# A change to a kernel

A Trainium2 kernel in raw Bass. Each change is traced through the code before it is run; then its result is given, and at the end why.

## The inputs

From the reference program:

~~~python
kernel_name = 'mk_gnn_preln_d2_gnn_r64_27f813'
~~~

The reference program's inputs, by name, type and shape:

~~~text
x: float32 [256, 1024]
src: int32 [8448]
dst: int32 [8448]
edge_weight: float32 [8448]
L0_gnn_W_hh: float32 [2048, 1024]
L0_gnn_b_hh: float32 [1024]
L0_gnn_W_oo: float32 [2048, 1024]
L0_gnn_b_oo: float32 [1024]
L0_gnn_W_ho: float32 [2048, 1024]
L0_gnn_b_ho: float32 [1024]
L0_gnn_W_a: float32 [1024, 1]
L0_gnn_b_a: float32 [1]
L0_gnn_W_hn: float32 [2048, 1024]
L0_gnn_b_hn: float32 [1024]
L0_gnn_W_on: float32 [2048, 1024]
L0_gnn_b_on: float32 [1024]
L1_gnn_bias: float32 [1024]
~~~

## The kernel

This version passes the check below. Parts that the changes do not touch are left out, as marked.

~~~python
import concourse.bass as bass
from concourse import mybir
from contextlib import ExitStack
P = 128
N = 256
NT = N // P
D = 1024
KC = D // P
HALF = 512
E = 8448
ET = E // P
NH = 64
GT = 6
OO_TILES = 5
HO0 = 1 + OO_TILES
HO_TILES = ET - HO0
PAIRS = HO_TILES // (2 * GT)
VT = 2
UNITS = 10
WSLOTS = 4
STEP = WSLOTS
STEP0 = UNITS * KC - 2 * PAIRS * STEP
LAG = 3
RING = 3
EARLY = 2 * GT
SLOTS = 2 * GT
BIASES = 5
LOW0 = 32
EARLY_TILES = list(range(ET - GT, ET)) + list(range(GT))
NEG = -3.0e38
EPS = 1e-5
TAIL = (1, 0)
HH_AFTER = (4, 5, 6, 7)
CAST = 1056
def gnn_block(nc, x, edge_ids, dst_row, edge_w, weights, bias_rows, w_a, b_a, l1_bias, out):
    f32, f32r, bf16, i32 = mybir.dt.float32, mybir.dt.float32r, mybir.dt.bfloat16, mybir.dt.int32
    ALU = mybir.AluOpType
    ACT = mybir.ActivationFunctionType
    AX = mybir.AxisListType
    h_rows = nc.dram_tensor("h_rows", (N, D), f32, kind="Internal").ap()
    p_ho = nc.dram_tensor("p_ho", (N, D), f32, kind="Internal").ap()
    q_ho = nc.dram_tensor("q_ho", (N, D), f32, kind="Internal").ap()
    p_oo = nc.dram_tensor("p_oo", (N, D), f32, kind="Internal").ap()
    q_oo = nc.dram_tensor("q_oo", (N, D), f32, kind="Internal").ap()
    by_tile = lambda t: t.rearrange("(a p) d -> p a d", p=P)
    ctx = ExitStack()
    with ctx:
        sb = lambda name, shape, dt: ctx.enter_context(nc.sbuf_tensor(name, shape, dt))
        pb = lambda name, shape, dt: ctx.enter_context(nc.psum_tensor(name, shape, dt))
        sem = lambda name: ctx.enter_context(nc.semaphore(name))
        def shared(*makes):
            with ExitStack() as part:
                return [part.enter_context(nc.sbuf_tensor(*m)) for m in makes]
        _, hsh, hsl = shared(("t_low", [P, 2, NT, D], f32), ("hsh", [P, 2, KC, P], f32r),
                             ("hsl", [P, 2, KC, P], f32r))
        x1, AT, Wd, h2, h2T = shared(("x1", [P, NT, D], f32), ("AT", [P, NT, N], f32), ("Wd", [P, NT, N], f32),
                                     ("h2", [P, NT, N], f32), ("h2T", [P, NT, N], f32))
        T = sb("T", [P, 4, NT, D], f32)
        W = sb("W", [P, WSLOTS, D], f32)
        Wh = sb("Wh", [P, WSLOTS, D], f32r)
        Wl = sb("Wl", [P, WSLOTS, D], f32r)
        hTh = sb("hTh", [P, KC, N], f32r)
        hTl = sb("hTl", [P, KC, N], f32r)
        xs, h = shared(("xs", [P, NT, D], f32), ("h", [P, NT, D], f32))
        G = sb("G", [P, SLOTS, D], f32)
        wa = sb("wa", [P, D], f32)
        brep = sb("brep", [P, D], f32)
        biases = sb("biases", [LOW0 + 32, D], f32r)
        selr = sb("selr", [LOW0 + 32, BIASES, P], f32r)
        ids = sb("ids", [P, ET, 2], i32)
        idf = sb("idf", [P, ET, 2], f32)
        ewh = sb("ewh", [P, ET], f32r)
        ewl = sb("ewl", [P, ET], f32r)
        stage_p = sb("stage_p", [P, 2 * GT], i32)
        stage_q = sb("stage_q", [P, 2 * GT], i32)
        stage_h = sb("stage_h", [P, 2], i32)
        dstb = sb("dstb", [P, E], bf16)
        brow, sel, ew = shared(("brow", [LOW0 + 32, D], f32), ("sel", [LOW0 + 32, BIASES, P], f32),
                               ("ew", [P, ET], f32))
        eqT = sb("eqT", [P, 2, NT, GT * P], bf16)
        negm = sb("negm", [P, NT, GT * P], bf16)
        ident = sb("ident", [P, P], f32)
        iota = sb("iota", [P, N], f32)
        pid = sb("pid", [P, NT], f32)
        zero = sb("zero", [P, HALF], bf16)
# ... lines 86 to 100 left out
        ex = sb("ex", [P, 2, GT + NT], f32)
        exh = sb("exh", [P, 2, GT], f32r)
        exl = sb("exl", [P, 2, GT], f32r)
        ohd = sb("ohd", [P, RING, N], f32r)
        ohs = sb("ohs", [P, RING, N], bf16)
        R = sb("R", [P, RING, 4, N], f32r)
        A = sb("A", [P, NT, N], f32)
        den = sb("den", [P, NT], f32)
        psG = pb("psG", [P, 4, HALF], f32)
        psB = pb("psB", [P, 2, HALF], f32)
        psA = pb("psA", [P, NT, N], f32)
        psW = pb("psW", [P, NT, N], f32)
        psM = psB[:, 0, GT // 2 * P:GT // 2 * P + 3 * GT]
        rowsB = psB[:, :, 0:GT // 2 * P]
        hT_banks = [psB[:, 0, :], psB[:, 1, :], psA[:, :, :].rearrange("p c n -> p (c n)"),
                    psW[:, :, :].rearrange("p c n -> p (c n)")]
        s_x, s_ids, s_ew, s_wa, s_small, s_dstb = map(sem, ("x_in", "ids_in", "ew_in", "wa_in", "small_in", "dstb_in"))
        s_w = [sem(f"w_in{i}") for i in range(WSLOTS)]
        s_hi, s_lo, s_wused = sem("w_high_made"), sem("w_low_made"), sem("w_used")
        s_hTl, s_hsTl = sem("hT_low"), sem("hsT_low")
        s_ohs, s_prod = sem("src_onehot"), sem("src_products")
        s_lb = sem("l1_bias_in")
        s_const, s_pool = sem("const_made"), sem("pool_step")
        s_hst, s_hg = sem("h_stored"), [sem("hsrc_in"), sem("hdst_in")]
        s_tab = [sem("p_ho_stored"), sem("q_ho_stored"), sem("p_oo_stored"), sem("q_oo_stored")]
        s_gp = [sem(f"p_rows{i}") for i in range(SLOTS)]
        s_gq = [sem(f"q_rows{i}") for i in range(SLOTS)]
        s_claim = sem("slot_claimed")
        s_used = sem("rows_used")
        s_v = sem("vector_step")
        s_h, s_hT, s_hTc = sem("h_made"), sem("hT_made"), sem("hT_copied")
        s_hsT, s_hsTc = sem("hsT_made"), sem("hsT_copied")
        s_evac = sem("unit_copied")
# ... lines 134 to 137 left out
        s_oh, s_ohu = sem("onehot_ready"), sem("onehot_used")
        s_acc = sem("group_added")
# ... lines 140 to 149 left out
        def _(sp):
            for t in range(NT):
                sp.dma_start(xs[:, t, :], by_tile(x)[:, t, :]).then_inc(s_x, 16)
            sp.dma_start(ids[:, :, :], edge_ids).then_inc(s_ids, 16)
            def load(v, s):
                row = (v * WSLOTS + s) * P
                sp.dma_start(W[:, s, :], weights[bass.ds(row, P), :]).then_inc(s_w[s], 16)
            for s in range(WSLOTS):
                load(0, s)
            sp.dma_start(ew[:, :], edge_w).then_inc(s_ew, 16)
            sp.wait_ge(s_const, 1)
            for p0 in (0, LOW0):
                sp.dma_start(brow[p0:p0 + BIASES, :], bias_rows).then_inc(s_small, 16)
            sp.dma_start(bar[:, :], b_a.broadcast_to((P, 1))).then_inc(s_small, 16)
            for s in range(WSLOTS):
                sp.wait_ge(s_lo, s + 1)
                load(1, s)
            sp.dma_start(wa[:, :], w_a.broadcast_to((P, D))).then_inc(s_wa, 16)
            with sp.Fori(2, UNITS * KC // WSLOTS) as v:
                for s in range(WSLOTS):
                    sp.wait_ge(s_lo, v * WSLOTS + s + 1 - WSLOTS)
                    load(v, s)
            sp.dma_start(brep[:, :], l1_bias.broadcast_to((P, D))).then_inc(s_lb, 16)
            sp.wait_ge(s_tab[2], 16)
            sp.dma_start(x1[:, :, :], by_tile(x)).then_inc(s_xlo, 16)
            for n, t in enumerate(TAIL):
                sp.wait_ge(s_ylo, n + 1)
                sp.dma_start(by_tile(out)[:, t, N:D], x1[:, t, N:D]).then_inc(s_out, 16)
            for n, t in enumerate(TAIL):
                sp.wait_ge(s_o, n + 1)
                sp.dma_start(by_tile(out)[:, t, 0:N], x1[:, t, 0:N]).then_inc(s_out, 16)
            sp.wait_ge(s_out, 16 * 2 * NT)
        @block.gpsimd
        def _(pool):
            nc.gpsimd.memset(ident[:, :], 0.0).then_inc(s_pool, 1)
            nc.gpsimd.memset(sel[:, :, :], 0.0).then_inc(s_pool, 1)
            nc.gpsimd.memset(brow[:, :], 0.0).then_inc(s_pool, 1)
            nc.gpsimd.memset(zero[:, :], 0.0)
            nc.gpsimd.memset(epst[:, :], EPS)
# ... lines 189 to 192 left out
            nc.gpsimd.iota(pid[:, :], pattern=[[P, NT]], base=0, channel_multiplier=1,
                           allow_small_or_imprecise_dtypes=True)
            pool.wait_ge(s_pool, 3)
            nc.gpsimd.affine_select(out=ident[:, :], in_=ident[:, :], compare_op=ALU.not_equal, fill=1.0, base=0,
                                    pattern=[[-1, P]], channel_multiplier=1)
            nc.gpsimd.affine_select(out=sel[:, :, :], in_=sel[:, :, :], compare_op=ALU.not_equal, fill=1.0, base=0,
                                    pattern=[[-1, BIASES], [0, P]], channel_multiplier=1).then_inc(s_pool, 1)
            pool.wait_ge(s_pool, 4)
            nc.gpsimd.affine_select(out=sel[:, :, :], in_=sel[:, :, :], compare_op=ALU.not_equal, fill=1.0, base=-LOW0,
                                    pattern=[[-1, BIASES], [0, P]], channel_multiplier=1).then_inc(s_const, 1)
            pool.wait_ge(s_ids, 16)
            nc.gpsimd.tensor_copy(stage_h[:, :], ids[:, 0, :])
            nc.gpsimd.tensor_copy(stage_p[:, :], ids[:, HO0:HO0 + 2 * GT, 0])
            nc.gpsimd.tensor_copy(stage_q[:, :], ids[:, HO0:HO0 + 2 * GT, 1])
            nc.gpsimd.tensor_copy(idf[:, :, :], ids[:, :, :]).then_inc(s_pool, 1)
            pool.wait_ge(s_pool, 5)
            pool.wait_ge(s_hst, 16)
            for c in range(2):
                nc.gpsimd.indirect_dma_start(out=G[:, SLOTS - 2 + c, :], out_offset=None, in_=h_rows,
# ... lines 212 to 216 left out
            def p_rows(slot, table):
                nc.gpsimd.indirect_dma_start(out=G[:, slot, :], out_offset=None, in_=table,
                                             in_offset=bass.IndirectOffsetOnAxis(ap=stage_p[:, slot:slot + 1], axis=0)
                                             ).then_inc(s_gp[slot], 16)
            def q_rows(lap, slot, table):
                pool.wait_ge(s_gp[slot], 16 * (lap + 1))
                pool.sem_inc(s_claim, 1)
                nc.gpsimd.indirect_dma_start(out=G[:, slot, :], out_offset=None, in_=table,
                                             in_offset=bass.IndirectOffsetOnAxis(ap=stage_q[:, slot:slot + 1], axis=0),
                                             compute_op=ALU.add).then_inc(s_gq[slot], 16)
            def pair(i, first, last):
                n0 = SLOTS * i
                lag = SLOTS if first else LAG
                for j in range(SLOTS):
                    if not first:
                        pool.wait_ge(s_used, n0 + j + 1 - SLOTS)
                        pool.sem_inc(s_claim, 1)
                    elif j == 0:
                        pool.wait_ge(s_tab[0], 16)
                        pool.wait_ge(s_hT, 4)
                    elif j == SLOTS - 2:
                        pool.wait_ge(s_hsT, 4)
                    p_rows(j, p_ho)
                    if j == LAG - 1 and not first:
                        for k in range(SLOTS):
                            pool.wait_ge(s_gq[k], 16 * i)
                        pool.sem_inc(s_claim, 1)
                        nc.gpsimd.tensor_copy(stage_q[:, :], ids[:, bass.ds(HO0 + n0, SLOTS), 1]
                                              ).then_inc(s_pool, 1)
                        pool.wait_ge(s_pool, 5 + 2 * i)
                        pool.sem_inc(s_claim, 1)
                    if j >= lag:
                        q_rows(i, j - lag, q_ho)
                if first:
                    pool.wait_ge(s_tab[1], 16)
                for k in range(SLOTS - lag, SLOTS):
                    q_rows(i, k, q_ho)
                if not last:
                    nc.gpsimd.tensor_copy(stage_p[:, :], ids[:, bass.ds(HO0 + n0 + SLOTS, SLOTS), 0]
                                          ).then_inc(s_pool, 1)
                    pool.wait_ge(s_pool, 6 + 2 * i)
                    pool.sem_inc(s_claim, 1)
            pair(0, True, False)
            with pool.Fori(1, PAIRS - 1) as i:
                pair(i, False, False)
            pair(PAIRS - 1, False, True)
            nc.gpsimd.tensor_copy(stage_p[:, 0:OO_TILES], ids[:, 1:HO0, 0]).then_inc(s_pool, 1)
            for k in range(SLOTS):
                pool.wait_ge(s_gq[k], 16 * PAIRS)
            nc.gpsimd.tensor_copy(stage_q[:, 0:OO_TILES], ids[:, 1:HO0, 1]).then_inc(s_pool, 1)
            pool.wait_ge(s_pool, 5 + 2 * (PAIRS - 1) + 2)
            pool.wait_ge(s_tab[2], 16)
            pool.wait_ge(s_tab[3], 16)
            for j in range(OO_TILES):
                pool.wait_ge(s_used, HO_TILES + j + 1 - SLOTS)
                p_rows(j, p_oo)
            for j in range(OO_TILES):
                q_rows(PAIRS, j, q_oo)
        @block.scalar
        def _(act):
            act.wait_ge(s_var, NT)
            act.wait_ge(s_const, 1)
            nc.scalar.activation(sd[:, :], mv[:, :, 1], ACT.Sqrt, bias=epst[:, 0:1]).then_inc(s_sd, 1)
            for t in range(NT):
                act.wait_ge(s_nb, 1)
                nc.scalar.activation(h[:, t, :], xs[:, t, :], ACT.Relu, bias=nb[:, t:t + 1],
                                     scale=rs[:, t:t + 1]).then_inc(s_h, 1)
            act.wait_ge(s_h, NT)
            act.dma_start(by_tile(h_rows), h[:, :, :]).then_inc(s_hst, 16)
            def high(q, slot, lap, first=False):
                act.wait_ge(s_w[slot], 16 * (lap + 1))
                if not first:
                    act.wait_ge(s_wused, q - WSLOTS + 1)
                nc.scalar.copy(Wh[:, slot, :], W[:, slot, :]).then_inc(s_hi, 1)
            def highs(q0, q1):
                for q in range(q0, q1):
                    high(q, q % WSLOTS, q // WSLOTS, first=q < WSLOTS)
            def evac(u, banks):
                act.wait_ge(s_wused, KC * (u + 1))
                for dst, src in banks:
                    nc.scalar.copy(dst, src).then_inc(s_evac, 1)
            def banks_to(tile):
                return [(tile[:, b // 2, b % 2 * HALF:(b % 2 + 1) * HALF], psG[:, b, :]) for b in range(4)]
            def hs_high(r):
                act.wait_ge(s_hsT, r + 1)
                nc.scalar.copy(hsh[:, r // 2, 4 * (r % 2):4 * (r % 2) + 4, :],
                               psB[:, r % 2, :].rearrange("p (k e) -> p k e", e=P)).then_inc(s_hsTc, 1)
# ... lines 304 to 308 left out
            act.wait_ge(s_ew, 16)
            nc.scalar.copy(ewh[:, :], ew[:, :]).then_inc(s_ewh, 1)
            act.wait_ge(s_small, 48)
            nc.scalar.copy(biases[:, :], brow[:, :]).then_inc(s_bh, 1)
# ... lines 313 to 317 left out
            evac(0, banks_to(T[:, 0, :, :]))
            act.wait_ge(s_evac, 4)
            act.dma_start(by_tile(p_ho), T[:, 0, :, :]).then_inc(s_tab[0], 16)
            highs(KC + 4, 2 * KC + 3)
            evac(1, banks_to(T[:, 1, :, :]))
            act.wait_ge(s_evac, 8)
            act.dma_start(by_tile(q_ho), T[:, 1, :, :]).then_inc(s_tab[1], 16)
            def product(n, r, factors, q):
                act.wait_ge(s_ohs, n + 1)
                for i, val in enumerate(factors):
                    last = nc.scalar.activation(R[:, r, q + i, :], ohs[:, r, :], ACT.Copy, scale=val.bitcast(f32))
                last.then_inc(s_prod, 1)
            def products(g, par, tile0, k0, k1, early=False):
                for k in range(k0, k1):
                    factors = [exh[:, par, k:k + 1], exl[:, par, k:k + 1]]
                    if not early:
                        col = bass.ds(tile0 + k, 1)
                        factors += [ewh[:, col], ewl[:, col]]
                    product(EARLY + g * GT + k, k % RING, factors, 0)
            for i in range(EARLY):
                highs(2 * KC + 3 + i, 2 * KC + 4 + i)
                col = slice(EARLY_TILES[i], EARLY_TILES[i] + 1)
                product(i, i % RING, [ewh[:, col], ewl[:, col]], 2)
            highs(2 * KC + 3 + EARLY, 4 * KC + 4)
            def exps(g, par):
                act.wait_ge(s_ed, g + 1)
                nc.scalar.activation(ex[:, par, :], ed[:, par, :], ACT.Exp).then_inc(s_ex, 1)
            def step(g, par, tile0):
                q0, lap = STEP0 + g * STEP, g + STEP0 // STEP
                products(g, par, tile0, 0, 3)
                high(q0 + 2, 2, lap)
                products(g, par, tile0, 3, 4)
                high(q0 + 3, 3, lap)
                products(g, par, tile0, 4, 5)
                exps(g + 1, 1 - par)
                high(q0 + STEP, 0, lap + 1)
                products(g, par, tile0, 5, GT)
                high(q0 + STEP + 1, 1, lap + 1)
# ... lines 356 to 360 left out
            act.dma_start(by_tile(p_oo), T[:, 0, :, :]).then_inc(s_tab[2], 16)
            step(0, 0, HO0)
            step(1, 1, HO0 + GT)
            act.wait_ge(s_tab[1], 16)
            evac(5, banks_to(T[:, 1, :, :]))
            act.wait_ge(s_evac, 16)
            act.dma_start(by_tile(q_oo), T[:, 1, :, :]).then_inc(s_tab[3], 16)
            with act.Fori(1, 1 + VT) as j:
                for r in range(2):
                    step(2 * j + r, r, HO0 + (2 * j + r) * GT)
                act.wait_ge(s_wused, KC * (j + 6))
                for b in range(4):
                    nc.scalar.copy(T[:, bass.ds(j + 1, 1), b // 2, b % 2 * HALF:(b % 2 + 1) * HALF].rearrange("p a d -> p (a d)"),
                                   psG[:, b, :]).then_inc(s_evac, 1)
            for g in range(2 + 2 * VT, 2 * PAIRS - 1):
                step(g, g % 2, HO0 + g * GT)
            g, q = 2 * PAIRS - 1, UNITS * KC - STEP
            products(g, 1, 0, 0, 2, early=True)
            exps(g + 1, 0)
            products(g, 1, 0, 2, 3, early=True)
            highs(q + 2, q + 3)
            products(g, 1, 0, 3, 5, early=True)
            highs(q + 3, q + 4)
            products(g, 1, 0, 5, GT, early=True)
            nc.scalar.activation(warm[:, :], epst[:, :], ACT.Sqrt)
            products(g + 1, 0, 0, 0, GT, early=True)
            act.wait_ge(s_tab[3], 16)
            act.wait_ge(s_ohu, EARLY + GT * (2 * PAIRS + 1))
            nc.scalar.copy(Wd[:, :, :], psW[:, :, :]).then_inc(s_Wd, 1)
            for j in range(NT):
                act.wait_ge(s_AT, j + 1)
                nc.scalar.copy(AT[:, j, :], psB[:, j, 0:N]).then_inc(s_ATc, 1)
            for n, t in enumerate(TAIL):
                act.wait_ge(s_st2, n + 1)
                nc.scalar.activation(sd[:, t:t + 1], mv[:, t, 1:2], ACT.Sqrt, bias=epst[:, 0:1]).then_inc(s_sd2, 1)
                act.wait_ge(s_nb2, n + 1)
                nc.scalar.activation(h2[:, t, :], x1[:, t, 0:N], ACT.Relu, bias=nb[:, t:t + 1],
                                     scale=rs[:, t:t + 1]).then_inc(s_h2, 1)
                act.wait_ge(s_h2T, n + 1)
                nc.scalar.copy(h2T[:, :, t * P:(t + 1) * P], psB[:, t, 0:N].rearrange("p (j n) -> p j n", n=P)
                               ).then_inc(s_h2Tc, 1)
        @block.vector
        def _(dve):
            steps = [0]
            def chain(ins):
                steps[0] += 1
                ins.then_inc(s_v, 1)
                dve.wait_ge(s_v, steps[0])
            def norm(rows, t, var_sem):
                for b in range(2):
                    chain(nc.vector.bn_stats(st[:, t, b, :], rows[:, t, b * HALF:(b + 1) * HALF]))
                nc.vector.bn_aggr(mv[:, t, :], st[:, t, :, :].rearrange("p b s -> p (b s)")).then_inc(var_sem, 1)
# ... lines 413 to 419 left out
            def low(q, slot):
                dve.wait_ge(s_hi, q + 1)
                nc.vector.tensor_tensor(Wl[:, slot, :], W[:, slot, :], Wh[:, slot, :].bitcast(f32), ALU.subtract
                                        ).then_inc(s_lo, 1)
            def lows(q0, q1):
                for q in range(q0, q1):
                    low(q, q % WSLOTS)
            def onehots(n, r, tile, first=False):
                if not first:
                    dve.wait_ge(s_ohu, n + 1 - RING)
                nc.vector.tensor_scalar(ohs[:, r, :], iota[:, :], idf[:, bass.ds(tile, 1), 0], None, ALU.is_equal
                                        ).then_inc(s_ohs, 1)
                nc.vector.tensor_scalar(ohd[:, r, :], iota[:, :], idf[:, bass.ds(tile, 1), 1], None, ALU.is_equal
                                        ).then_inc(s_oh, 1)
            def onehot(g, tile0, k):
                onehots(EARLY + g * GT + k, k % RING, tile0 + k)
            for b in range(4):
# ... lines 437 to 459 left out
            CH = 13
            def rows(lap, par, k0, k1):
                for k in range(k0, k1):
                    slot = par * GT + k
                    dve.wait_ge(s_gq[slot], 16 * (lap + 1))
                    nc.vector.scalar_tensor_tensor(out=G[:, slot, :], in0=G[:, slot, :], scalar=0.0, in1=wa[:, :],
                                                   op0=ALU.max, op1=ALU.mult, accum_out=lg[:, par, k:k + 1]
                                                   ).then_inc(s_used, 1)
            def logits(g, par, n_used):
                dve.wait_ge(s_used, n_used)
                nc.vector.tensor_scalar(lg[:, par, :], lg[:, par, :], bar[:, 0:1], None, ALU.add).then_inc(s_lg, 1)
            def masks(g, par, base, tile0):
                for c in range(NT):
                    dsts = dstb[:, bass.ds(tile0 * P, GT * P)]
                    nc.vector.tensor_scalar(eqT[:, par, c, :], dsts, pid[:, c:c + 1], None, ALU.is_equal
                                            ).then_inc(s_ind, 1)
                    nc.vector.tensor_scalar(negm[:, c, :], dsts, pid[:, c:c + 1], NEG, ALU.not_equal, ALU.mult
                                            ).then_inc(s_v, 1)
            def post1(g, par, base, tile0=None):
                if tile0 is not None:
                    masks(g, par, base, tile0)
                dve.wait_ge(s_v, base + 2)
                dve.wait_ge(s_bc, g + 1)
                dve.sem_inc(s_rowsok, 1)
                for c in range(NT):
                    nc.vector.tensor_tensor_reduce(
                        out=negm[:, c, :].rearrange("p (a e) -> p a e", a=2), in0=rowsB,
                        in1=negm[:, c, :].rearrange("p (a e) -> p a e", a=2), scale=1.0,
                        scalar=mx[:, 1 - par, c:c + 1], op0=ALU.add, op1=ALU.max,
                        accum_out=mx[:, par, c:c + 1]).then_inc(s_v, 1)
                dve.wait_ge(s_v, base + 4)
                nc.vector.tensor_tensor(ed[:, par, GT:GT + NT], mx[:, 1 - par, :], mx[:, par, :], ALU.subtract
                                        ).then_inc(s_v, 1)
                nc.vector.tensor_copy(msp[:, :, 0], mx[:, par, :]).then_inc(s_v, 1)
                dve.wait_ge(s_v, base + 6)
                nc.vector.tensor_tensor(mres[:, 0, :], mx[:, par, :], msp[:, :, 0], ALU.subtract).then_inc(s_v, 1)
                dve.wait_ge(s_v, base + 7)
                nc.vector.tensor_copy(msp[:, :, 1], mres[:, 0, :]).then_inc(s_v, 1)
                dve.wait_ge(s_v, base + 8)
                nc.vector.tensor_tensor(mres[:, 1, :], mres[:, 0, :], msp[:, :, 1], ALU.subtract).then_inc(s_v, 1)
                dve.wait_ge(s_v, base + 9)
                nc.vector.tensor_copy(msp[:, :, 2], mres[:, 1, :]).then_inc(s_m, 1)
            def post2(g, par, base):
                dve.wait_ge(s_mg, g + 1)
                nc.vector.tensor_reduce(mg[:, :], psM.rearrange("p (t s) -> p t s", s=3), AX.X, ALU.add
                                        ).then_inc(s_v, 1)
                dve.wait_ge(s_v, base + 10)
                nc.vector.tensor_tensor(ed[:, par, 0:GT], lg[:, par, :], mg[:, :], ALU.subtract).then_inc(s_ed, 1)
            def post3(g, par, base):
                dve.wait_ge(s_ex, g + 1)
                nc.vector.tensor_copy(exh[:, par, :], ex[:, par, 0:GT]).then_inc(s_v, 1)
                dve.wait_ge(s_v, base + 11)
                nc.vector.tensor_tensor(exl[:, par, :], ex[:, par, 0:GT], exh[:, par, :].bitcast(f32), ALU.subtract
                                        ).then_inc(s_v, 1)
                dve.wait_ge(s_v, base + 12)
            def add(g, par, first=False, sums=False):
                dve.wait_ge(s_ohu, EARLY + GT * (g + 1))
                if not first:
                    dve.wait_ge(s_acc, g)
                for c in range(NT):
                    last = nc.vector.scalar_tensor_tensor(out=A[:, c, :], in0=A[:, c, :],
                                                          scalar=ex[:, par, GT + c:GT + c + 1], in1=psA[:, c, :],
                                                          op0=ALU.mult, op1=ALU.add,
                                                          **({"accum_out": den[:, c:c + 1]} if sums else {}))
                last.then_inc(s_acc, 1)
            base0 = steps[0]
            def vbase(g):
                return base0 + g * (CH - 1)
            def step(g, par, row, first=False, second=False):
                tile0 = HO0 + g * GT
                nxt, at = 1 - par, vbase(g + 1)
                lowered = lambda s: low(STEP0 + g * STEP + s, s)
                lowered(0)
                row(0)
                if not first:
                    add(g - 1, nxt, second)
                onehot(g, tile0, 0)
                post1(g + 1, nxt, at, tile0 + GT)
                onehot(g, tile0, 1)
                onehot(g, tile0, 2)
                lowered(1)
                row(1)
                onehot(g, tile0, 3)
                row(2)
                post2(g + 1, nxt, at)
                onehot(g, tile0, 4)
                row(3)
                onehot(g, tile0, 5)
                lowered(2)
                row(4)
                post3(g + 1, nxt, at)
                lowered(3)
                row(5)
            def loop_step(g, j, par, **more):
                step(g, par, lambda k: rows(j + 1, par, k, k + 1), **more)
                logits(g + 2, par, (g + 3) * GT)
            def hh_low(i):
                low(2 * KC + i, i % WSLOTS)
                if i < EARLY:
                    onehots(i, i % RING, EARLY_TILES[i], first=i < RING)
# ... lines 560 to 565 left out
            logits(0, 0, GT)
            dve.wait_ge(s_wused, KC * 4)
            nc.vector.scalar_tensor_tensor(out=psG[:, 0:2, :].rearrange("p b d -> p (b d)"),
                                           in0=psG[:, 0:2, :].rearrange("p b d -> p (b d)"), scalar=0.0,
# ... lines 570 to 591 left out
            loop_step(2 * j + 1, j, 1)
            g = 2 * PAIRS - 2
            def last_rows(k):
                if k == 0:
                    nc.vector.tensor_copy(lg[:, 0, 0:1], lg0[:, :]).then_inc(s_used, 1)
                    return
                dve.wait_ge(s_gq[k - 1], 16 * (PAIRS + 1))
                nc.vector.scalar_tensor_tensor(out=G[:, k - 1, :], in0=G[:, k - 1, :], scalar=0.0, in1=wa[:, :],
                                               op0=ALU.max, op1=ALU.mult, accum_out=lg[:, 0, k:k + 1]
                                               ).then_inc(s_used, 1)
            step(g, 0, last_rows)
            g += 1
            tile0, last, at = HO0 + g * GT, g + 1, vbase(g + 1)
            masks(last, 0, at, 0)
            logits(last, 0, HO_TILES + GT)
            lowered = lambda s: low(STEP0 + g * STEP + s, s)
            lowered(0)
            add(g - 1, 0)
            onehot(g, tile0, 0)
            onehot(g, tile0, 1)
            post1(last, 0, at)
            onehot(g, tile0, 2)
            post2(last, 0, at)
            lowered(1)
            onehot(g, tile0, 3)
            post3(last, 0, at)
            onehot(g, tile0, 4)
            lowered(2)
            onehot(g, tile0, 5)
            lowered(3)
            onehot(last, 0, 0)
            onehot(last, 0, 1)
            add(g, 1)
            for k in range(2, GT):
                onehot(last, 0, k)
            g = last
            add(g, 0, sums=True)
            steps[0] = vbase(g + 1)
            dve.wait_ge(s_acc, g + 1)
            chain(nc.vector.tensor_scalar(den[:, :], den[:, :], 0.5, None, ALU.max))
            chain(nc.vector.reciprocal(den[:, :], den[:, :]))
            for c in range(NT):
                nc.vector.tensor_scalar(A[:, c, :], A[:, c, :], den[:, c:c + 1], None, ALU.mult).then_inc(s_alpha, 1)
            dve.wait_ge(s_lb, 16)
            dve.wait_ge(s_xlo, 16)
            for n, t in enumerate(TAIL):
                for half in range(2):
                    cols = slice(half * HALF, (half + 1) * HALF)
                    dve.wait_ge(s_up, 2 * n + half + 1)
                    chain(nc.vector.scalar_tensor_tensor(out=x1[:, t, cols], in0=psG[:, 2 * t + half, :], scalar=0.0,
                                                         in1=x1[:, t, cols], op0=ALU.max, op1=ALU.add))
                    chain(nc.vector.bn_stats(st[:, t, half, :], x1[:, t, cols]))
                nc.vector.bn_aggr(mv[:, t, :], st[:, t, :, :].rearrange("p b s -> p (b s)")).then_inc(s_st2, 1)
# ... lines 645 to 648 left out
            for n, t in enumerate(TAIL):
                nc.vector.tensor_tensor(x1[:, t, N:D], x1[:, t, N:D], brep[:, N:D], ALU.add).then_inc(s_ylo, 1)
                dve.wait_ge(s_h2, n + 1)
                chain(nc.vector.tensor_tensor(x1[:, t, 0:N], x1[:, t, 0:N], brep[:, 0:N], ALU.add))
            for n, t in enumerate(TAIL):
                dve.wait_ge(s_y, n + 1)
                nc.vector.tensor_tensor(x1[:, t, 0:N], x1[:, t, 0:N], (psW, psA)[t][:, 0, :], ALU.add).then_inc(s_o, 1)
        @block.tensor
        def _(pe):
            pe.wait_ge(s_const, 1)
            pe.wait_ge(s_h, NT)
            for b in range(4):
                for q in range(4):
# ... lines 662 to 664 left out
            def free(bank, copied):
                if copied is not None:
                    pe.wait_ge(s_evac, copied + bank + 1)
            def chunk(q, k, tiles, opened=False, last=True, copied=None):
                pe.wait_ge(s_lo, q + 1)
                s = k % WSLOTS
                for high, low, rows, bank in tiles:
                    passes = ((high, Wh), (high, Wl), (low, Wh))
                    for n, (lhs, rhs) in enumerate(passes):
                        for half in range(2):
                            if k == 0 and n == 0:
                                free(bank + half, copied)
                            ins = nc.tensor.matmul(psG[rows, bank + half, :], lhs(k),
                                                   rhs[:, s, half * HALF:(half + 1) * HALF],
                                                   start=not opened and k == 0 and n == 0,
                                                   stop=last and k == KC - 1 and n == 2)
                ins.then_inc(s_wused, 1)
            def bias(row, tiles, copied=None):
                for _, _, rows, bank in tiles:
                    for half in range(2):
                        free(bank + half, copied)
                        nc.tensor.matmul(psG[rows, bank + half, :], selr[:, row, rows],
                                         biases[:, half * HALF:(half + 1) * HALF], start=True, stop=False)
            def node_tile(rows, t):
                cols = slice(t * P + rows.start, t * P + rows.stop)
                return (lambda k: hTh[:, k, cols], lambda k: hTl[:, k, cols], rows, 2 * t)
            nodes = [node_tile(slice(0, P), t) for t in range(NT)]
            for k in range(KC):
                if k % 2 == 0:
                    pe.wait_ge(s_hTl, k // 2 + 1)
                chunk(k, k, nodes)
                if k == 3:
                    pe.wait_ge(s_hTl, 4)
                    nc.tensor.matmul(psW[:, :, :].rearrange("p c n -> p (c n)"), zero[:, 0:P], zero[:, :],
                                     start=True, stop=False, skip_group_check=True)
                if k in HH_AFTER:
                    r = HH_AFTER.index(k)
                    if r % 2 == 0:
                        pe.wait_ge(s_hg[r // 2], 16)
                    if r >= 2:
                        pe.wait_ge(s_hsTl, r - 1)
                    for q in range(4):
                        kk = 4 * (r % 2) + q
                        last = nc.tensor.transpose(psB[:, r % 2, q * P:(q + 1) * P],
                                                   G[:, SLOTS - 2 + r // 2, kk * P:(kk + 1) * P], ident[:, :])
                    last.then_inc(s_hsT, 1)
            pe.wait_ge(s_bl, 1)
            pe.wait_ge(s_bh, 2)
            bias(0, nodes, copied=0)
            for k in range(KC):
                chunk(KC + k, k, nodes, opened=True)
            def place(n, r, parts):
                pe.wait_ge(s_oh, n + 1)
                pe.wait_ge(s_prod, n + 1)
                for c in range(NT):
                    for q in parts:
                        ins = nc.tensor.matmul((psA if q < 2 else psW)[:, c, :], ohd[:, r, c * P:(c + 1) * P],
                                               R[:, r, q, :], start=False, stop=False, skip_group_check=True)
                ins.then_inc(s_ohu, 1)
            pe.wait_ge(s_hsTl, 4)
            for c in range(2):
                ends = [(lambda k, c=c: hsh[:, c, k, :], lambda k, c=c: hsl[:, c, k, :], slice(0, P), 0)]
                if c == 0:
                    bias(1, ends, copied=4)
                for k in range(KC):
                    chunk((2 + c) * KC + k, k, ends, opened=True, last=c == 1)
                    i = c * KC + k
                    if i < EARLY:
                        place(i, i % RING, (2, 3))
            def spread(g, par):
                pe.wait_ge(s_lg, g + 1)
                for k in range(GT):
                    a, q = divmod(k, GT // 2)
                    last = nc.tensor.matmul(psB[:, a, q * P:(q + 1) * P],
                                            lg[:, par, k:k + 1].broadcast_to((P, P)), ident[:, :],
                                            start=True, stop=True)
                last.then_inc(s_bc, 1)
            def edge_max(g, par):
                pe.wait_ge(s_ind, (g + 1) * 2)
                pe.wait_ge(s_m, g + 1)
                for k in range(GT):
                    for c in range(NT):
                        last = nc.tensor.matmul(psM[:, 3 * k:3 * k + 3], eqT[:, par, c, k * P:(k + 1) * P],
                                                msp[:, c, :], start=c == 0, stop=c == NT - 1)
                last.then_inc(s_mg, 1)
            def sums(g, k0, k1, first=False, early=False):
                if k0 == 0:
                    if not first:
                        pe.wait_ge(s_acc, g)
                    nc.tensor.matmul(psA[:, :, :].rearrange("p c n -> p (c n)"), zero[:, 0:P], zero[:, :],
                                     start=True, stop=False, skip_group_check=True)
                for k in range(k0, k1):
                    place(EARLY + g * GT + k, k % RING, (0, 1) if early else (0, 1, 2, 3))
            def step(g, par, q, k0, tiles=nodes, row=None, copied=None, first=False):
                def chunks(n):
                    chunk(q + n, k0 + n, tiles, opened=row is not None, copied=copied if row is None else None)
                spread(g + 1, 1 - par)
                if row is not None and k0 == 0:
                    bias(row, tiles, copied)
                chunks(0)
                sums(g, 0, 3, first)
                edge_max(g + 1, 1 - par)
                chunks(1)
                sums(g, 3, GT)
                chunks(2)
                chunks(3)
            spread(0, 0)
            pe.wait_ge(s_hh, 1)
            for k in range(KC):
                chunk(4 * KC + k, k, nodes, copied=4)
                if k == 3:
                    edge_max(0, 0)
            copied = lambda j: 8 + 4 * j
            q = lambda g: STEP0 + g * STEP
            step(0, 0, q(0), 0, row=4, copied=copied(0), first=True)
            step(1, 1, q(1), STEP, row=4)
            with pe.Fori(1, 1 + VT) as j:
                step(2 * j, 0, q(2 * j), 0, copied=copied(j))
                step(2 * j + 1, 1, q(2 * j + 1), STEP)
            g = 2 + 2 * VT
            step(g, 0, q(g), 0, row=3, copied=copied(1 + VT))
            step(g + 1, 1, q(g + 1), STEP, row=3)
            heads = [node_tile(slice(0, NH), 0)]
            step(g + 2, 0, q(g + 2), 0, tiles=heads, row=2)
            g += 3
            spread(g + 1, 0)
            chunk(q(g), STEP, heads, opened=True)
            sums(g, 0, 1, early=True)
            edge_max(g + 1, 0)
            sums(g, 1, 3, early=True)
            chunk(q(g) + 1, STEP + 1, heads, opened=True)
            sums(g, 3, GT, early=True)
            chunk(q(g) + 2, STEP + 2, heads, opened=True)
            chunk(q(g) + 3, STEP + 3, heads, opened=True)
            sums(g + 1, 0, GT, early=True)
            for j in range(NT):
                for c in range(NT):
                    pe.wait_ge(s_alpha, c + 1)
                    last = nc.tensor.transpose(psB[:, j, c * P:(c + 1) * P], A[:, c, j * P:(j + 1) * P], ident[:, :])
                last.then_inc(s_AT, 1)
            pe.wait_ge(s_ATc, NT)
            pe.wait_ge(s_evac, 8 + 4 * 4)
            for t, parts in ((1, ((slice(0, P), 3),)), (0, ((slice(0, NH), 2), (slice(NH, P), 3)))):
                for half in range(2):
                    for rows, v in parts:
                        for j in range(NT):
                            last = nc.tensor.matmul(psG[rows, 2 * t + half, :],
                                                    AT[:, j, t * P + rows.start:t * P + rows.stop],
                                                    T[:, v, j, half * HALF:(half + 1) * HALF],
                                                    start=False, stop=j == NT - 1,
                                                    skip_group_check=True)
                    last.then_inc(s_up, 1)
            pe.wait_ge(s_Wd, 1)
            for n, t in enumerate(TAIL):
                pe.wait_ge(s_h2, n + 1)
                for j in range(NT):
                    last = nc.tensor.transpose(psB[:, t, j * P:(j + 1) * P], h2[:, t, j * P:(j + 1) * P], ident[:, :])
                last.then_inc(s_h2T, 1)
                pe.wait_ge(s_h2Tc, n + 1)
                for j in range(NT):
                    last = nc.tensor.matmul((psW, psA)[t][:, 0, :], h2T[:, j, t * P:(t + 1) * P], Wd[:, j, :],
                                            start=j == 0, stop=j == NT - 1)
                last.then_inc(s_y, 1)
def kernel(**inputs):
# ... lines 829 to 832 left out
    D_ = 1024
# ... lines 834 to 850 left out
    aps = [nc.dram_tensor(k, v.shape, mybir.dt.from_np(v.dtype), kind="ExternalInput").ap() for k, v in arrays.items()]
    out = nc.dram_tensor("out", a["x"].shape, mybir.dt.float32, kind="ExternalOutput").ap()
# ... lines 853 to 855 left out
~~~

## The check

Each version is built for the chip and then run in the instruction-level simulator with its race detector on. The run must end, and the outputs must be finite and agree with the reference within bounds. A version can fail by a data race, a semaphore race, a deadlock, NaN or inf, wrong values, a read of memory that it has not written, or a refusal by the build. The simulator fills memory that was never written with NaN and refuses most reads of bytes that still belong to an earlier tile.

## Change 1, to the kernel above

~~~diff
--- before.py
+++ after.py
@@ -26,6 +26,7 @@
 SLOTS = 2 * GT
 BIASES = 5
 LOW0 = 32
+END = EARLY + (2 * PAIRS - 1) * GT
 EARLY_TILES = list(range(ET - GT, ET)) + list(range(GT))
 NEG = -3.0e38
 EPS = 1e-5
@@ -62,6 +63,8 @@
         hTh = sb("hTh", [P, KC, N], f32r)
         hTl = sb("hTl", [P, KC, N], f32r)
         xs, h = shared(("xs", [P, NT, D], f32), ("h", [P, NT, D], f32))
+        _, ohs_end, ohd_end = shared(("g_low", [P, GT, D], f32), ("ohs_end", [P, EARLY, N], bf16),
+                                     ("ohd_end", [P, EARLY, N], f32r))
         G = sb("G", [P, SLOTS, D], f32)
         wa = sb("wa", [P, D], f32)
         brep = sb("brep", [P, D], f32)
@@ -110,6 +113,7 @@
         psB = pb("psB", [P, 2, HALF], f32)
         psA = pb("psA", [P, NT, N], f32)
         psW = pb("psW", [P, NT, N], f32)
+        end_place = lambda i, part: R[:, i % GT // 2, 2 * (i % 2) + part, :]
         psM = psB[:, 0, GT // 2 * P:GT // 2 * P + 3 * GT]
         rowsB = psB[:, :, 0:GT // 2 * P]
         hT_banks = [psB[:, 0, :], psB[:, 1, :], psA[:, :, :].rearrange("p c n -> p (c n)"),
@@ -118,6 +122,7 @@
         s_w = [sem(f"w_in{i}") for i in range(WSLOTS)]
         s_hi, s_lo, s_wused = sem("w_high_made"), sem("w_low_made"), sem("w_used")
         s_hTl, s_hsTl = sem("hT_low"), sem("hsT_low")
+        s_oh_end, s_exs = sem("end_onehots"), sem("exp_split")
         s_ohs, s_prod = sem("src_onehot"), sem("src_products")
         s_lb = sem("l1_bias_in")
         s_const, s_pool = sem("const_made"), sem("pool_step")
@@ -272,6 +277,11 @@
                 p_rows(j, p_oo)
             for j in range(OO_TILES):
                 q_rows(PAIRS, j, q_oo)
+            pool.wait_ge(s_used, HO_TILES)
+            for i, tile in enumerate(EARLY_TILES):
+                nc.gpsimd.tensor_scalar(ohs_end[:, i, :], iota[:, :], idf[:, tile, 0:1], None, ALU.is_equal)
+                nc.gpsimd.tensor_scalar(ohd_end[:, i, :], iota[:, :], idf[:, tile, 1:2], None, ALU.is_equal
+                                        ).then_inc(s_oh_end, 1)
         @block.scalar
         def _(act):
             act.wait_ge(s_var, NT)
@@ -327,13 +337,11 @@
                 for i, val in enumerate(factors):
                     last = nc.scalar.activation(R[:, r, q + i, :], ohs[:, r, :], ACT.Copy, scale=val.bitcast(f32))
                 last.then_inc(s_prod, 1)
-            def products(g, par, tile0, k0, k1, early=False):
+            def products(g, par, tile0, k0, k1):
                 for k in range(k0, k1):
-                    factors = [exh[:, par, k:k + 1], exl[:, par, k:k + 1]]
-                    if not early:
-                        col = bass.ds(tile0 + k, 1)
-                        factors += [ewh[:, col], ewl[:, col]]
-                    product(EARLY + g * GT + k, k % RING, factors, 0)
+                    col = bass.ds(tile0 + k, 1)
+                    product(EARLY + g * GT + k, k % RING,
+                            [exh[:, par, k:k + 1], exl[:, par, k:k + 1], ewh[:, col], ewl[:, col]], 0)
             for i in range(EARLY):
                 highs(2 * KC + 3 + i, 2 * KC + 4 + i)
                 col = slice(EARLY_TILES[i], EARLY_TILES[i] + 1)
@@ -374,16 +382,26 @@
                                    psG[:, b, :]).then_inc(s_evac, 1)
             for g in range(2 + 2 * VT, 2 * PAIRS - 1):
                 step(g, g % 2, HO0 + g * GT)
-            g, q = 2 * PAIRS - 1, UNITS * KC - STEP
-            products(g, 1, 0, 0, 2, early=True)
-            exps(g + 1, 0)
-            products(g, 1, 0, 2, 3, early=True)
+            q = UNITS * KC - STEP
+            def end_product(i):
+                act.wait_ge(s_oh_end, i + 1)
+                if i % GT == 0:
+                    act.wait_ge(s_exs, 2 * PAIRS + i // GT)
+                act.wait_ge(s_ohu, END + i - GT + 1 if i >= GT else END - RING + i // 2 + 1)
+                for part, val in enumerate((exh, exl)):
+                    last = nc.scalar.activation(end_place(i, part), ohs_end[:, i, :], ACT.Copy,
+                                                scale=val[:, 1 - i // GT, i % GT:i % GT + 1].bitcast(f32))
+                last.then_inc(s_prod, 1)
+            for i in range(3):
+                end_product(i)
             highs(q + 2, q + 3)
-            products(g, 1, 0, 3, 5, early=True)
+            for i in range(3, GT):
+                end_product(i)
+            exps(2 * PAIRS, 0)
             highs(q + 3, q + 4)
-            products(g, 1, 0, 5, GT, early=True)
+            for i in range(GT, 2 * GT):
+                end_product(i)
             nc.scalar.activation(warm[:, :], epst[:, :], ACT.Sqrt)
-            products(g + 1, 0, 0, 0, GT, early=True)
             act.wait_ge(s_tab[3], 16)
             act.wait_ge(s_ohu, EARLY + GT * (2 * PAIRS + 1))
             nc.scalar.copy(Wd[:, :, :], psW[:, :, :]).then_inc(s_Wd, 1)
@@ -512,6 +530,7 @@
                 nc.vector.tensor_tensor(exl[:, par, :], ex[:, par, 0:GT], exh[:, par, :].bitcast(f32), ALU.subtract
                                         ).then_inc(s_v, 1)
                 dve.wait_ge(s_v, base + 12)
+                dve.sem_inc(s_exs, 1)
             def add(g, par, first=False, sums=False):
                 dve.wait_ge(s_ohu, EARLY + GT * (g + 1))
                 if not first:
@@ -601,29 +620,19 @@
                                                ).then_inc(s_used, 1)
             step(g, 0, last_rows)
             g += 1
-            tile0, last, at = HO0 + g * GT, g + 1, vbase(g + 1)
+            last, at = g + 1, vbase(g + 1)
+            add(g - 1, 0)
+            logits(last, 0, HO_TILES + GT)
             masks(last, 0, at, 0)
-            logits(last, 0, HO_TILES + GT)
             lowered = lambda s: low(STEP0 + g * STEP + s, s)
             lowered(0)
-            add(g - 1, 0)
-            onehot(g, tile0, 0)
-            onehot(g, tile0, 1)
             post1(last, 0, at)
-            onehot(g, tile0, 2)
             post2(last, 0, at)
             lowered(1)
-            onehot(g, tile0, 3)
             post3(last, 0, at)
-            onehot(g, tile0, 4)
             lowered(2)
-            onehot(g, tile0, 5)
             lowered(3)
-            onehot(last, 0, 0)
-            onehot(last, 0, 1)
             add(g, 1)
-            for k in range(2, GT):
-                onehot(last, 0, k)
             g = last
             add(g, 0, sums=True)
             steps[0] = vbase(g + 1)
@@ -747,26 +756,36 @@
                         last = nc.tensor.matmul(psM[:, 3 * k:3 * k + 3], eqT[:, par, c, k * P:(k + 1) * P],
                                                 msp[:, c, :], start=c == 0, stop=c == NT - 1)
                 last.then_inc(s_mg, 1)
-            def sums(g, k0, k1, first=False, early=False):
-                if k0 == 0:
-                    if not first:
-                        pe.wait_ge(s_acc, g)
-                    nc.tensor.matmul(psA[:, :, :].rearrange("p c n -> p (c n)"), zero[:, 0:P], zero[:, :],
-                                     start=True, stop=False, skip_group_check=True)
+            def clear(g, first=False):
+                if not first:
+                    pe.wait_ge(s_acc, g)
+                nc.tensor.matmul(psA[:, :, :].rearrange("p c n -> p (c n)"), zero[:, 0:P], zero[:, :],
+                                 start=True, stop=False, skip_group_check=True)
+            def sums(g, k0, k1):
                 for k in range(k0, k1):
-                    place(EARLY + g * GT + k, k % RING, (0, 1) if early else (0, 1, 2, 3))
+                    place(EARLY + g * GT + k, k % RING, (0, 1, 2, 3))
+            def end_sums(i0, i1):
+                for i in range(i0, i1):
+                    pe.wait_ge(s_oh_end, i + 1)
+                    pe.wait_ge(s_prod, END + i + 1)
+                    for c in range(NT):
+                        for part in range(2):
+                            ins = nc.tensor.matmul(psA[:, c, :], ohd_end[:, i, c * P:(c + 1) * P], end_place(i, part),
+                                                   start=False, stop=False, skip_group_check=True)
+                    ins.then_inc(s_ohu, 1)
             def step(g, par, q, k0, tiles=nodes, row=None, copied=None, first=False):
                 def chunks(n):
                     chunk(q + n, k0 + n, tiles, opened=row is not None, copied=copied if row is None else None)
-                spread(g + 1, 1 - par)
                 if row is not None and k0 == 0:
                     bias(row, tiles, copied)
                 chunks(0)
-                sums(g, 0, 3, first)
+                clear(g, first)
+                sums(g, 0, 3)
                 edge_max(g + 1, 1 - par)
                 chunks(1)
                 sums(g, 3, GT)
                 chunks(2)
+                spread(g + 2, par)
                 chunks(3)
             spread(0, 0)
             pe.wait_ge(s_hh, 1)
@@ -774,6 +793,7 @@
                 chunk(4 * KC + k, k, nodes, copied=4)
                 if k == 3:
                     edge_max(0, 0)
+            spread(1, 1)
             copied = lambda j: 8 + 4 * j
             q = lambda g: STEP0 + g * STEP
             step(0, 0, q(0), 0, row=4, copied=copied(0), first=True)
@@ -787,16 +807,14 @@
             heads = [node_tile(slice(0, NH), 0)]
             step(g + 2, 0, q(g + 2), 0, tiles=heads, row=2)
             g += 3
-            spread(g + 1, 0)
+            clear(g)
+            end_sums(0, GT)
             chunk(q(g), STEP, heads, opened=True)
-            sums(g, 0, 1, early=True)
             edge_max(g + 1, 0)
-            sums(g, 1, 3, early=True)
-            chunk(q(g) + 1, STEP + 1, heads, opened=True)
-            sums(g, 3, GT, early=True)
-            chunk(q(g) + 2, STEP + 2, heads, opened=True)
-            chunk(q(g) + 3, STEP + 3, heads, opened=True)
-            sums(g + 1, 0, GT, early=True)
+            for n in range(1, STEP):
+                chunk(q(g) + n, STEP + n, heads, opened=True)
+            clear(g + 1)
+            end_sums(GT, 2 * GT)
             for j in range(NT):
                 for c in range(NT):
                     pe.wait_ge(s_alpha, c + 1)
~~~

### Trace

1. The hunks, in order.
 - Constant `END`: 12 + 9*6 = 66.
 - `ohs_end`, `ohd_end`: a freed overlay ahead of `G`.
 - `end_place`: slots inside `R`.
 - Semaphores `s_oh_end`, `s_exs`.
 - Pool: 24 `tensor_scalar` after `s_used >= 60`.
 - ACT: `products` loses `early`; `end_product` covers groups 9 and 10; `exps(10)` and the last `highs` move.
 - DVE: `post3` increments `s_exs`; the tail loses its one-hots, and `add(8)` and `logits(10)` move forward.
 - PE: `clear` is split from `sums`; `end_sums` is new; `spread(g+2)` sits before `chunks(3)`; `spread(1, 1)` stands before the steps; the tail is reordered.

2. Constants. ET=66, HO0=6, HO_TILES=60, PAIRS=5, EARLY=12, RING=3, STEP0=40. Groups 0..8 use `place`, so `s_ohu` and `s_prod` reach 12+54=66=END. The end adds 12, giving 78. ACT's wait for `Wd` is 12+6*11=78, and `add(9)` and `add(10)` wait for 72 and 78. These agree.

3. Where do the new tensors lie? `shared` releases its part, so `g_low` starts where `G` starts, by the same construction that puts `xs, h` under `G`. `g_low` takes 6*4096=24576 bytes, `ohs_end` 12*256*2=6144 (24576..30720), `ohd_end` 12*256*4=12288 (30720..43008). Those bytes are `G` slots 6..10. Does another user remain? Group 9 uses slots 6..11 on its last lap, and the OO rows use slots 0..4, below byte 20480. Groups 0..9 give 60 row increments, the 60th being group 9's slot 11. Pool waits `s_used, HO_TILES`, after DVE's in-place writes there. The gathers into those slots were awaited through `s_gq` by DVE and by Pool itself. The early PE reads of slots 10 and 11 precede `s_hsT` 4, on which Pool waited. The overlay is free.

4. Are the Pool operands legal and written? `iota` and `idf` are SBUF, and `idf[:, tile, 0:1]` is [P,1]. `idf` was copied by Pool and awaited at `s_pool` 5. Each Q7 core reads only its own partitions here, so the cross-core hazard in the Trainium skill's GPSIMD Engine Reference does not arise. The fill of `iota` lies in left-out lines; the printed DVE one-hots already read it. No operand is PSUM. Outputs are bf16 and f32r, the same types the DVE form wrote; the values 0 and 1 are exact. The Trainium skill does not say more about f32r output on this engine, so a small build risk remains. `ohs_end` has no increment of its own, but `ohd_end` follows it on the same queue over the same partitions and carries one. The skill's GPSIMD page has each core start instruction N+1 after finishing its share of N, and the increment needs all eight cores.

5. Tiles and factors. i=0: tile 60, group 9, par 1, k 0. i=5: tile 65. i=6: tile 0, group 10, par 0. i=11: tile 5. `val[:, 1 - i // GT, i % GT]` picks par 1, then par 0. Parts 2 and 3 of these tiles were placed in `psW` early, so only parts 0 and 1 are due. Matches.

6. Is `R` free when overwritten? i=0,1 use slot 0 (q 0,1 and 2,3); the last reader is place n=63, finished at 64; the wait is 66-3+0+1=64. i=2,3: 65. i=4,5: 66. i=6 uses i=0's place and waits 67, which is `end_sums` item 0; i=11 waits 72, item 5. Closed by `act.wait_ge(s_ohu, ...)`.

7. Is `exh` complete? `post3(g)` brings `s_exs` to g+1, provided group 0 also runs `post3` (its call is in left-out lines). i=0 waits 10, after `post3(9)` in DVE step 8; i=6 waits 11, after `post3(10)`. The increment follows `dve.wait_ge(s_v, base + 12)`, which covers `exl`. `post3(10)` overwrites `exh[:,0]` after `s_ex` 11, which ACT signals after its group 8 products.

8. `exps(10,0)` overwrites `ex[:,0]`. `add(8)` and `post3(8)` read it. The wait `s_ed >= 11` comes from `post2(10)`, later on the FIFO DVE queue than `add(8)`. Ordered.

9. Does moved `spread(g+2)` collide in `psB`? It overwrites `rowsB`, read by `post1(g+1)`, and shares bank 0 with `psM`, read by `post2(g+1)`. Its `start=True` also clears the bank's bits, per the skill's PSUM page. It waits `s_lg >= g+3`, signalled by `logits(g+2)` at the end of DVE step g, after both readers. For g=8, `logits(10)` follows all of step 8, including `post2(9)`. The next read, `post1(g+2)`, waits `s_bc`. `spread(1,1)` stays at its former queue position. No bank conflict.

10. Can the earlier spread deadlock? PE in step g waits on DVE's end of step g before chunk 40+4g+3. DVE needs one-hots up to k=5, hence `s_ohu` from n-3, which lies in `sums`, earlier on PE. `lowered(3)` needs `high(q0+3)`, which waits `s_wused >= q0`, the previous step. ACT's `high(q0+5)` needs chunk q0+1, before the spread. `post2` needs `edge_max(g+1)`, also before. Rows need Pool: row 5 of group 2i needs `p_rows(8)`, with `s_used >= 12i-3`, met a step earlier. Middle trip g=4: `s_lg` 7, nothing later than chunk 58 is required. DVE's step 0 call is left out; printed `step` fits.

11. Tail, PE against the rest. `spread(10)` in step 8 waits `s_lg` 11. DVE does `add(8)` (`s_ohu` 66, already placed by PE; `s_acc` 8), then `logits(10)` with `s_used` 60+6=66. PE finishes chunk 75, `clear(9)` sees `s_acc` 9, and `end_sums(0,6)` needs `s_prod` 67..72. ACT gives 67..69, then `high(78)` needs `s_wused` 75, met; then 70..72. Chunk 76 needs `low(76)`, fed by `high(76)` in ACT step 8.

12. Continuing: `edge_max(10)` needs `post1(10)` via `s_m`; DVE reaches it after `masks` and `low(76)`. `post2(10)` then gives `s_ed` 11, ACT's `exps(10)` gives `s_ex` 11, and `post3(10)` gives `s_exs` 11. `high(79)` needs `s_wused` 76, met. Chunks 77..79 follow DVE's lows. `add(9)` needs 72, met, and gives `s_acc` 10 for `clear(10)`. Items 6..11 lead to 78 and `add(10)`. No cycle.

13. Removed blocks. The DVE one-hots for groups 9 and 10 went, with their `s_ohu` waits; no remaining wait needs `s_oh` or `s_ohs` beyond 66. `masks(10,0)` overwrites `eqT[:,0]`, last read by `edge_max(8)`, covered by `s_mg` 9 in `post2(8)`. Its two `s_v` increments keep their place before `post1`, so the base counts hold.

14. Weighing. No fault follows from the printed lines. The riskiest access is the Pool write over `G` slots 6..10, closed by `pool.wait_ge(s_used, HO_TILES)`; next is the advanced spread, closed by `pe.wait_ge(s_lg, g + 1)`. Left-out lines and the f32r output on Pool leave some doubt. The forecast is that the version passes.

Verdict before the run: it passes the check (chance of passing: 84 in 100).

### Result

The version passed the check.

## Why change 1 passed

A near version failed with a data race:

~~~text
RaceCondition: Single-core race (core 0)
READ(exh) without proper synchronization with prior op WRITE(exh) which is DVE instruction #496, but this READ is only synchronized with DVE instructions through #492.
Prior Instruction I-2518 : DVE TensorCopy wait:S[exp_out]>=10 out=[dt.float32r@exh_set+6:[[12, 128], [1, 6]]] in=[dt.float32@ex_set+8:[[16, 128], [1, 6]]]  update:S[vector_step]++1
Current Instruction I-1446 : ACT Activation wait:S[onehot_used]>=64 out=[dt.float32r@R_set:[[3072, 128], [1, 256]]] in=[dt.bfloat16@ohs_end_set:[[3072, 128], [1, 256]], 0, dt.float32@exh_set+6:[[12, 128], [1, 1]], 0] func=ActivationFunctionType.Copy 
~~~

From that version to this one:

~~~diff
--- before.py
+++ after.py
@@ -123,5 +123,5 @@
         s_hi, s_lo, s_wused = sem("w_high_made"), sem("w_low_made"), sem("w_used")
         s_hTl, s_hsTl = sem("hT_low"), sem("hsT_low")
-        s_oh_end = sem("end_onehots")
+        s_oh_end, s_exs = sem("end_onehots"), sem("exp_split")
         s_ohs, s_prod = sem("src_onehot"), sem("src_products")
         s_lb = sem("l1_bias_in")
@@ -386,4 +386,6 @@
             def end_product(i):
                 act.wait_ge(s_oh_end, i + 1)
+                if i % GT == 0:
+                    act.wait_ge(s_exs, 2 * PAIRS + i // GT)
                 act.wait_ge(s_ohu, END + i - GT + 1 if i >= GT else END - RING + i // 2 + 1)
                 for part, val in enumerate((exh, exl)):
@@ -529,4 +531,5 @@
                                         ).then_inc(s_v, 1)
                 dve.wait_ge(s_v, base + 12)
+                dve.sem_inc(s_exs, 1)
             def add(g, par, first=False, sums=False):
                 dve.wait_ge(s_ohu, EARLY + GT * (g + 1))
~~~

The weak place was ACT's first read of `exh` for group 9.

Before the change, `product` waited `s_ohs`. For group 9 that meant `onehot(g, tile0, 0)`, which DVE issued after `post3(9)` and its `dve.wait_ge(s_v, base + 12)`. The one-hot wait therefore also ordered the split exponentials. With these one-hots on Pool, `s_oh_end` covers DVE only up to the 60th `s_used` increment, for which Pool waits; that is the last row of DVE step 7, before `post3(9)` in step 8.

The near version had only `s_oh_end` and `s_ohu >= 64` there. The latter follows place 63, whose one-hots DVE makes before `post3(9)`. ACT's own earlier `s_ohs` waits reach at most the one-hot of group 8, k 5, which is also before `post3(9)`. The message agrees: the read of `exh_set+6` (par 1, k 0), with `wait:S[onehot_used]>=64`, is synchronized through DVE #492, while the `TensorCopy` into `exh` is #496.

Here `dve.sem_inc(s_exs, 1)` stands after `dve.wait_ge(s_v, base + 12)`, so both `exh` and `exl` are complete. `act.wait_ge(s_exs, 2 * PAIRS + i // GT)` asks 10 at i=0 and 11 at i=6, which are `post3(9)` and `post3(10)`. The deciding rule, a write on one engine needs a wait that covers it before another engine reads, comes from the message and agrees with the Trainium skill's account of independent engines.

The trace in hindsight. The forecast was right. Step 7 decided it: `s_exs` reaches 10 and 11 only after both halves of the split are written. Recounted and correct: END 66, final `s_ohu` 78, overlay end 43008 (slots 6..10), `R` waits 64, 65, 66, then 67..72.

Step 13 lists only the `s_ohu` waits as lost with the DVE one-hots; the order they gave ACT on `exh` went too, and step 7 closes that. Step 14 ranks the overlay and the spread as riskiest, although the near run broke at `exh`.

Steps 4, 7 and 10 lean on left-out lines. The result settles for build and simulator the f32r output on Pool and the earlier `spread`; a chip run is not run.

To carry over. When one-hot production moves from one engine to another, check which other data the consumer's wait on the old producer also covered, here `exh` and `exl` from `post3`, and find the new wait that covers each.
